# A change to a kernel

A Trainium2 kernel in raw Bass. Each change is traced through the code before it is run; then its result is given, and at the end why.

## The inputs

From the reference program:

~~~python
kernel_name = 'mk_decoder_preln_d2_seqx_r8_45b320'
~~~

The reference program's inputs, by name, type and shape:

~~~text
x: float32 [1, 1024, 128]
ctx_768: float32 [1, 6404, 96]
mask_BxS_bf1: bool [1, 1024]
mask_BxS2_bf1: bool [1, 6404]
L0_attn_norm_w: float32 [128]
L0_attn_in_proj_w: float32 [512, 128]
L0_attn_conv_w: float32 [256, 4]
L0_attn_conv_b: float32 [256]
L0_attn_x_proj_w: float32 [40, 256]
L0_attn_dt_proj_w: float32 [256, 8]
L0_attn_dt_proj_b: float32 [256]
L0_attn_A_log: float32 [256, 16]
L0_attn_D: float32 [256]
L0_attn_out_proj_w: float32 [128, 256]
L0_xattn_Wq: float32 [128, 128]
L0_xattn_bq: float32 [128]
L0_xattn_Wk: float32 [96, 128]
L0_xattn_bk: float32 [128]
L0_xattn_Wv: float32 [96, 128]
L0_xattn_bv: float32 [128]
L0_ffn_gate_w: float32 [128, 8]
L0_ffn_gate_b: float32 [8]
L0_ffn_expert_w: float32 [8, 128, 128]
L0_ffn_expert_b: float32 [8, 128]
L1_attn_WQ: float32 [128, 128]
L1_attn_WK: float32 [128, 128]
L1_attn_WV: float32 [128, 128]
L1_xattn_Wq: float32 [128, 128]
L1_xattn_Wk: float32 [96, 128]
L1_xattn_Wv: float32 [96, 128]
L1_xattn_W_film_in: float32 [128, 256]
L1_xattn_b_film_in: float32 [256]
L1_xattn_W_film_out: float32 [128, 256]
L1_xattn_b_film_out: float32 [256]
L1_xattn_g_norm_in: float32 [128]
L1_xattn_b_norm_in: float32 [128]
L1_xattn_g_norm_out: float32 [128]
L1_xattn_b_norm_out: float32 [128]
L1_xattn_g_ffn: float32 [128]
L1_xattn_b_ffn: float32 [128]
L1_xattn_W1: float32 [128, 512]
L1_xattn_b1: float32 [512]
L1_xattn_W2: float32 [512, 128]
L1_xattn_b2: float32 [128]
L1_xattn_log_dt: float32 [128]
L1_xattn_A_re: float32 [128, 64]
L1_xattn_A_im: float32 [128, 64]
L1_xattn_C_re: float32 [128, 64]
L1_xattn_C_im: float32 [128, 64]
L1_xattn_D_skip: float32 [128]
L1_xattn_mod_gate: float32 []
L1_ffn_ln1_w: float32 [128]
L1_ffn_ln2_w: float32 [128]
L1_ffn_Wq: float32 [128, 128]
L1_ffn_bq: float32 [128]
L1_ffn_Wk: float32 [128, 32]
L1_ffn_bk: float32 [32]
L1_ffn_Wv: float32 [128, 32]
L1_ffn_bv: float32 [32]
L1_ffn_qn_w: float32 [8]
L1_ffn_kn_w: float32 [8]
L1_ffn_Wg: float32 [8, 8]
L1_ffn_bg: float32 [8]
L1_ffn_Wo: float32 [128, 128]
L1_ffn_bo: float32 [128]
L1_ffn_Wr: float32 [128, 8]
L1_ffn_br: float32 [8]
L1_ffn_W1: float32 [8, 128, 512]
L1_ffn_b1: float32 [8, 512]
L1_ffn_W2: float32 [8, 256, 128]
L1_ffn_b2: float32 [8, 128]
~~~

## The kernel

This version passes the check below. Parts that the changes do not touch are left out, as marked.

~~~python
import itertools
from contextlib import ExitStack
import numpy as np
import concourse.bass as bass
from concourse import mybir
ALU = mybir.AluOpType
ACT = mybir.ActivationFunctionType
F32 = mybir.dt.float32
BF16 = mybir.dt.bfloat16
U8 = mybir.dt.uint8
AX = mybir.AxisListType.X
P = 128
S = 1024
D = 128
NT = S // P
S2 = 6404
DC = 96
HALF = 512
# ... lines 19 to 24 left out
class Memory:
    used = []
    def __init__(self, nc, ctx, name):
        self.nc, self.ctx, self.name = nc, ctx, name
    def sb(self, name, shape, dt=F32):
        return self.ctx.enter_context(self.nc.sbuf_tensor(f"{self.name}_{name}", shape, dt))
    def sem(self, name):
        handle = self.nc.alloc_semaphore(f"{self.name}_{name}")
        self.used.append(handle)
        return handle
def chained(eng, sem):
    count = [0]
    def link(ins):
        count[0] += 1
        ins.then_inc(sem, 1)
        eng.wait_ge(sem, count[0])
    return link
# ... lines 42 to 44 left out
def normalise(dve, link, x, stats, mv, rstd, var_ready, root_ready, xn, ready, second_eps=None,
              second=None):
# ... lines 47 to 61 left out
    for k, dst in enumerate((xn, second)[:n]):
# ... lines 63 to 75 left out
def mamba(nc, g, t, m):
# ... lines 77 to 79 left out
    ps = g["psum"]
# ... lines 81 to 121 left out
    x_loaded, loaded, consts = m.sem("x_loaded"), m.sem("loaded"), m.sem("consts")
    g["ctx_loaded"] = m.sem("ctx_loaded")
    chain = {e: m.sem(f"chain_{e}") for e in ("dve", "act", "pool")}
    h_ready, xn_ready, hT_psum, hT_ready, raw_done, tap_done, z_done, xi_copied, z_ready, conv_done, xi_ready = (
        m.sem(n) for n in ("h_ready", "xn_ready", "hT_psum", "hT_ready", "raw_done", "tap_done", "z_done",
                           "xi_copied", "z_ready", "conv_done", "xi_ready"))
    taps_ready, bc_done, dt_copied, bc_read, split_ready, dt_done, abs_ready, relu_ready = (
        m.sem(n) for n in ("taps_ready", "bc_done", "dt_copied", "bc_read", "split_ready", "dt_done", "abs_ready",
                           "relu_ready"))
    soft_ready, delta_ready, du_ready, x_added = (
        m.sem(n) for n in ("soft_ready", "delta_ready", "du_ready", "x_added"))
    b_bcast, c_bcast, b_copied, decay_ready, drive_ready, scanned, read_ready, summed = (
        m.sem(n) for n in ("b_bcast", "c_bcast", "b_copied", "decay_ready", "drive_ready",
                           "scanned", "read_ready", "summed"))
    acc_read, y_ready, out_done = m.sem("acc_read"), m.sem("y_ready"), m.sem("out_done")
    var_ready, root_ready = m.sem("var_ready"), m.sem("root_ready")
    N_LOADS = 13
    STEPS = NC * NS
    DT0 = BC3
    def wide(b):
        return ps[:, b:b + 2, :].rearrange("p b n -> p (b n)")
    with nc.Block() as block:
        @block.sync
        def _(sp):
# ... lines 146 to 160 left out
            ctx = g["ctx_rows"]
# ... lines 162 to 166 left out
        def _(dve):
# ... lines 168 to 243 left out
            def gated(c):
                dve.wait_ge(summed, NS * (c + 1))
                dve.scalar_tensor_tensor(out=y[:, c, :], in0=xi[:, c, :], scalar=skip[:, c:c + 1],
                                         in1=wide(4), op0=ALU.mult, op1=ALU.add).then_inc(acc_read, 1)
# ... lines 248 to 260 left out
            for b in range(2):
                dve.wait_ge(out_done, 4 * (b + 1))
                rows = g["x"][:, 4 * b:4 * b + 4, :]
                dve.tensor_tensor(rows, rows, ps[:, b, :].rearrange("p (i d) -> p i d", d=D), ALU.add)
# ... lines 265 to 270 stand in the diff
            pool.wait_ge(xn_ready, 1)
            pool.tensor_tensor(g["x"][:], g["x"][:], xn[:], ALU.add).then_inc(x_added, 1)
# ... lines 273 to 281 left out
        def _(pe):
            pe.wait_ge(loaded, 16 * N_LOADS)
            transpose_tiles(pe, h, g["ident"][:], ps, h_ready, hT_psum)
# ... lines 285 to 355 left out
        def _(act):
# ... lines 357 to 363 left out
            for n in range(2):
                act.wait_ge(hT_psum, 4 * (n + 1))
                act.activation(hT[:, pad + n * HALF:pad + (n + 1) * HALF], ps[:, n, :], ACT.Copy,
                               scale=norm_w[:, 0:1]).then_inc(hT_ready, 1)
# ... lines 368 to 397 left out
            def decay(n, q):
# ... lines 399 to 402 left out
                act.activation(ps[:, 6 + q, :], delta[:, c, q * HALF:(q + 1) * HALF], ACT.Exp,
                               scale=a_neg[:, c, k:k + 1]).then_inc(decay_ready, 1)
# ... lines 405 to 436 left out
    k["sem"] = {n: m.sem(f"s4d_{n}") for n in (
        "loaded", "dt_ready", "parts_ready", "small_ready", "small_done", "j_ready", "j_done",
        "left_ready", "i_ready", "sin_done", "grown", "decayed", "powers", "zeroed", "k_rows", "rows_copied",
        "k_psum", "k_ready")}
# ... lines 441 to 443 left out
    loaded = k["sem"]["loaded"]
# ... lines 445 to 451 left out
    sem = k["sem"]
# ... lines 453 to 469 left out
    link(dve.scalar_tensor_tensor(out=k["grow"][:], in0=k["tanh"][:], scalar=2.0, in1=k["tmp"][:],
                                  op0=ALU.mult, op1=ALU.mult))
    cos_b, sin_b, sin_half = k["angle"][:, 0, :], k["angle"][:, 1, :], k["angle"][:, 2, :]
    tt(k["er"][:], k["grow"][:], cos_b, ALU.mult)
    link(dve.scalar_tensor_tensor(out=k["tmp"][:], in0=sin_half, scalar=-2.0, in1=sin_half,
                                  op0=ALU.mult, op1=ALU.mult))
    tt(k["er"][:], k["er"][:], k["tmp"][:], ALU.add)
    link(dve.scalar_tensor_tensor(out=k["ei"][:], in0=k["grow"][:], scalar=1.0, in1=sin_b,
                                  op0=ALU.add, op1=ALU.mult))
# ... lines 479 to 539 left out
    dve.wait_ge(sem["k_ready"], D // PER_BANK)
    link(dve.tensor_tensor(k["k_tok"][0:1, 0, :], k["k_tok"][0:1, 0, :], k["d_skip"][:], ALU.add))
def s4d_pool(pool, k):
    sem = k["sem"]
# ... lines 544 to 553 left out
    sem = k["sem"]
    if step == 0:
        act.wait_ge(sem["loaded"], 16 * 8)
# ... lines 557 to 577 left out
    sem = k["sem"]
# ... lines 579 to 583 left out
    sem = k["sem"]
    act.wait_ge(sem["k_psum"], r + 1)
    act.activation(k["k_tok"][:, :, r * PER_BANK:(r + 1) * PER_BANK],
                   bank.rearrange("p (n x) -> p x n", x=32)[:, 0:NT, :], ACT.Copy).then_inc(sem["k_ready"], 1)
def s4d_tensor(pe, k, bank, q):
    sem = k["sem"]
# ... lines 590 to 598 left out
        last = pe.matmul(bank[32 * (c % 4):32 * (c % 4) + NT, slot * P:(slot + 1) * P], k["left"][:, d, :],
                         k["i_angle"][:, q % RING_Q, c, :], start=True, stop=True,
                         tile_position=(0, 32 * (c % 4)))
    last.then_inc(sem["k_rows"], 1)
def s4d_turn(pe, k, bank, r):
    sem = k["sem"]
    pe.wait_ge(sem["rows_copied"], r + 1)
    if r >= 1:
        pe.wait_ge(sem["k_ready"], r)
    for slot in range(4):
        last = pe.transpose(bank[:, slot * P:(slot + 1) * P], k["rows"][:, slot * P:(slot + 1) * P],
                            k["ident"][:])
    last.then_inc(sem["k_psum"], 1)
KT = -(-S2 // P)
# ... lines 613 to 623 left out
    sems = ("loaded", "mask_loaded", "masking_ready", "psum", "hi_ready", "rest_ready", "mid_ready", "low_ready")
# ... lines 625 to 629 left out
            "low": m.sb("film_low", [P, KEY_PARTS, CHUNK], BF16),
            "stored": [m.sem(f"film_stored_{r}") for r in range(KEY_PARTS)],
            "sem": {n: m.sem(f"film_{n}") for n in sems}}
# ... lines 633 to 635 left out
                 ).then_inc(f["sem"]["mask_loaded"], 16)
def film_key_store(sp, g, f):
    sem = f["sem"]
    for u, (c, w) in enumerate(UNITS):
        for k, part in enumerate(("hi", "mid", "low")):
# ... lines 641 to 652 left out
def film_key_tensor(pe, f, ctx_T, banks, u):
    sem = f["sem"]
    c, w = UNITS[u]
    if u == 0:
        pe.wait_ge(sem["loaded"], 16)
    else:
        pe.wait_ge(sem["rest_ready"], u)
    for b in range(0, w, HALF):
        cols = min(HALF, w - b)
        last = pe.matmul(banks[:, b // HALF, 0:cols], f["w"][:], ctx_T[0:DC, c + b:c + b + cols],
                         start=True, stop=True)
    last.then_inc(sem["psum"], 1)
def film_key_scalar(act, f, wide):
    sem = f["sem"]
# ... lines 667 to 678 left out
    sem = f["sem"]
# ... lines 680 to 682 left out
        dve.wait_ge(sem["low_ready"], u - KEY_RESTS + 1)
# ... lines 684 to 686 left out
    sem = f["sem"]
# ... lines 688 to 694 left out
            pool.wait_ge(sem["low_ready"], u)
        film_key_slot(pool, f, u)
        pool.tensor_tensor(f["low"][:, u % KEY_PARTS, 0:w], f["rest"][:, u % KEY_RESTS, 0:w],
                           f["mid"][:, u % KEY_PARTS, 0:w], ALU.subtract).then_inc(sem["low_ready"], 1)
    pool.wait_ge(sem["low_ready"], len(UNITS))
def spread_film_keys(act, g):
    ka, kb = g["ka"], g["kb"]
    def part(k):
# ... lines 703 to 707 left out
    for k, which in enumerate((1, 1, 2, 2)):
        act.dma_start(kb[k * DH:(k + 1) * DH, :, :], part(which)).then_inc(g["keys_spread"], 16)
NH, DH = 4, 32
def cross_attention(nc, g, t, m):
    CA = DC + 1
    ps = g["psum"]
    ctx_T = g["ctx_T"]
# ... lines 715 to 722 left out
    xT = m.sb("xT", [P, S])
    qT = m.sb("qT", [P, S])
# ... lines 725 to 732 left out
    loaded, w_v_loaded, ones_set = m.sem("loaded"), m.sem("w_v_loaded"), m.sem("ones_set")
    chain_dve, chain_pool = m.sem("chain_dve"), m.sem("chain_pool")
    var_ready, root_ready, xn_ready, xT_psum, xT_ready = (
        m.sem(n) for n in ("var_ready", "root_ready", "xn_ready", "xT_psum", "xT_ready"))
    q_done, q_ready, qc_done, qc_ready, score_done, max_read, top_ready = (
        m.sem(n) for n in ("q_done", "q_ready", "qc_done", "qc_ready", "score_done", "max_read",
                           "top_ready"))
    shift_done, shift_ready, prob_psum, prob_ready, pv_done, sum_ready, out_done = (
        m.sem(n) for n in ("shift_done", "shift_ready", "prob_psum", "prob_ready", "pv_done",
                           "sum_ready", "out_done"))
    N_LOADS = 4
    ctx = g["ctx_rows"]
# ... lines 745 to 755 left out
    with nc.Block() as block:
        @block.sync
        def _(sp):
            sp.dma_start(w_q[:], t["L0_xattn_Wq"]).then_inc(loaded, 16)
            sp.dma_start(b_q[:], t["L0_xattn_bq"].unsqueeze(1)).then_inc(loaded, 16)
            sp.dma_start(w_k[:, 0:DC], t["L0_Wk_T"]).then_inc(loaded, 16)
            sp.dma_start(w_k[:, DC:CA], t["L0_xattn_bk"].unsqueeze(1)).then_inc(loaded, 16)
            sp.wait_ge(ones_set, 1)
            sp.dma_start(w_v[0:DC, 0:D], t["L0_xattn_Wv"]).then_inc(w_v_loaded, 16)
            sp.dma_start(w_v[DC:CA, 0:D], t["L0_xattn_bv"].unsqueeze(0)).then_inc(w_v_loaded, 16)
            film_key_load(sp, t, film)
            s4d_load(sp, t, s4d)
            film_key_store(sp, g, film)
        @block.gpsimd
        def _(pool):
# ... lines 771 to 778 stand in the diff
            s4d_pool(pool, s4d)
        @block.vector
        def _(dve):
            link = chained(dve, chain_dve)
            normalise(dve, link, g["x"], stats, mv, rstd, var_ready, root_ready, xn, xn_ready)
            dve.wait_ge(ones_set, 1)
            for i in range(NT):
                for c in range(N_CHUNK):
                    n = N_CHUNK * i + c
                    dve.wait_ge(score_done, n + 1)
                    width = min(CHUNK, S2 - c * CHUNK)
                    dve.reduce_max(tops[:, i, c:c + 1], pair(2 * (n % SCORE_PAIRS))[:, 0:width],
                                   AX).then_inc(max_read, 1)
# ... lines 792 to 794 left out
            link(dve.reduce_max(top[:], tops[:], AX))
            dve.tensor_scalar(minus_top[:, :, DC], top[:], -1.0, None, ALU.mult).then_inc(top_ready, 1)
            s4d_vector(dve, link, s4d, ps[:, 4, :])
            dve.wait_ge(pv_done, KT)
            dve.tensor_copy(summed_c[:], pair(6)[0:CA, :]).then_inc(sum_ready, 1)
            for i in range(NT):
                dve.wait_ge(out_done, i + 1)
                bank = ps[:, i % 2, :]
# ... lines 803 to 807 left out
            transpose_tiles(pe, xn, g["ident"][:], ps, xn_ready, xT_psum)
# ... lines 809 to 873 left out
        def _(act):
# ... lines 875 to 889 left out
            for n in range(2):
                act.wait_ge(shift_done, n + 1)
                act.activation(qc_shifted[:, n * HALF:(n + 1) * HALF], ps[0:CA, n, :],
                               ACT.Copy).then_inc(shift_ready, 1)
            for k in range(KT):
# ... lines 895 to 904 left out
                act.activation(prob[0:rows, k % 3, :], pair(2 * (k % 2))[0:rows, :],
                               ACT.Exp).then_inc(prob_ready, 1)
def threshold_experts(nc, g, t, m):
    NE = 8
    THRESHOLD = 0.1
    ps = g["psum"]
# ... lines 911 to 917 stand in the diff
    xn = m.sb("xn", [P, NT, D])
    xT = m.sb("xT", [P, S])
    gates = m.sb("gates", [P, NT, NE])
    kept = m.sb("kept", [P, NT, NE])
# ... lines 922 to 928 stand in the diff
        m.sem(n) for n in ("kept_ready", "kT_psum", "kT_ready", "bias_done"))
    loaded, chain_dve = m.sem("loaded"), m.sem("chain_dve")
    var_ready, root_ready, xn_ready, xT_psum, xT_ready = (
# ... lines 932 to 937 stand in the diff
    with nc.Block() as block:
        @block.sync
        def _(sp):
# ... lines 941 to 947 stand in the diff
        @block.vector
        def _(dve):
# ... lines 950 to 958 stand in the diff
            link(dve.tensor_tensor(gates[:], gates[:], spread(total[:]), ALU.mult))
            link(dve.scalar_tensor_tensor(out=kept[:], in0=gates[:], scalar=THRESHOLD, in1=gates[:],
                                          op0=ALU.is_ge, op1=ALU.mult))
            link(dve.reduce_sum(total[:], kept[:], AX))
            link(dve.tensor_scalar(none[:], total[:], 0.0, None, ALU.is_equal))
            link(dve.tensor_tensor(total[:], total[:], none[:], ALU.add))
# ... lines 965 to 980 stand in the diff
        @block.tensor
        def _(pe):
            transpose_tiles(pe, xn, g["ident"][:], ps, xn_ready, xT_psum)
            pe.wait_ge(loaded, 16 * N_LOADS)
# ... lines 985 to 995 stand in the diff
                    last = pe.matmul(bank, xT[:, i * P:(i + 1) * P],
                                     w_e[:, 4 * h:4 * h + 4, :].rearrange("p e d -> p (e d)"),
                                     start=True, stop=True)
                last.then_inc(expert_done, 1)
                if i == 2:
                    pe.wait_ge(kept_ready, 1)
                    for k in range(NT):
                        last = pe.transpose(ps[0:NE, 6 + k // 4, (k % 4) * P:(k % 4 + 1) * P],
                                            kept[:, k, :], g["ident"][:])
# ... lines 1005 to 1011 left out
        def _(act):
            root(act, rstd, 1, var_ready, root_ready)
            for n in range(2):
                act.wait_ge(xT_psum, 4 * (n + 1))
                act.activation(xT[:, n * HALF:(n + 1) * HALF], ps[:, n, :], ACT.Copy).then_inc(xT_ready, 1)
            spread_film_keys(act, g)
            act.wait_ge(shifted, 1)
            act.activation(gates[:], gates[:], ACT.Exp).then_inc(exp_ready, 1)
# ... lines 1020 to 1025 stand in the diff
    w, tri_f = g["causal_w"], g["causal_tri"]
    stats = m.sb("stats", [P, NT, 6])
# ... lines 1028 to 1030 left out
    xT = m.sb("xT", [P, S])
    qT = m.sb("qT", [P, S])
    kT = m.sb("kT", [P, S])
    v = m.sb("v", [P, NT, D])
    penalty = m.sb("penalty", [P, S])
    score = m.sb("score", [P, 2, S])
    low = m.sb("low", [P, NT])
    total = m.sb("total", [P, NT])
    share = m.sb("share", [P, NT])
    pT = m.sb("pT", [P, 2, S])
# ... lines 1041 to 1050 stand in the diff
        @block.sync
        def _(sp):
            sp.wait_ge(g["keys_spread"], 16 * 8)
        @block.vector
# ... lines 1055 to 1135 stand in the diff
            root(act, rstd, 1, var_ready, root_ready)
# ... lines 1137 to 1160 stand in the diff
def segments(width):
    n = -(-width // 171)
# ... lines 1163 to 1165 left out
N_SEG = sum(len(segments(w)) for _, w in PIECES)
def film_context(nc, g, t, m):
    a = {"qa": m.sb("qa", [P, NH, S], BF16), "qb": m.sb("qb", [P, NH, S], BF16),
# ... lines 1169 to 1172 left out
    for part in (split_queries, search_and_weigh, search_general, weigh_again):
        with ExitStack() as ctx:
            part(nc, g, t, Memory(nc, ctx, part.__name__), a)
def split_queries(nc, g, t, m, a):
    ps = g["psum"]
    qa, qb = a["qa"], a["qb"]
    ROW = 3 * DH
# ... lines 1180 to 1183 left out
    xT = m.sb("xT", [P, S])
# ... lines 1185 to 1187 left out
    hi, mid, low = (parts[:, k, :] for k in range(3))
    q_rows = nc.dram_tensor("q_rows", (3, P, S), BF16).ap()
    loaded, ones_set, chain_dve = m.sem("loaded"), m.sem("ones_set"), m.sem("chain_dve")
    var_ready, root_ready, xn_ready, xT_psum, xT_ready, q_done, q_ready = (
        m.sem(n) for n in ("var_ready", "root_ready", "xn_ready", "xT_psum", "xT_ready", "q_done", "q_ready"))
    part_ready = [m.sem(f"part_ready_{k}") for k in range(3)]
    stored = [m.sem(f"stored_{k}") for k in range(3)]
    rest_ready, spread = m.sem("rest_ready"), m.sem("spread")
    xn = g["xn"]
    with nc.Block() as block:
        @block.sync
        def _(sp):
# ... lines 1200 to 1217 stand in the diff
            link = chained(dve, chain_dve)
            normalise(dve, link, g["x"], stats, mv, rstd, var_ready, root_ready, xn, xn_ready)
            for n in range(2):
                cols = slice(n * HALF, (n + 1) * HALF)
                dve.wait_ge(q_ready, n + 1)
                dve.tensor_copy(hi[:, cols], q[:, cols]).then_inc(part_ready[0], 1)
                dve.wait_ge(part_ready[0], n + 1)
                dve.tensor_tensor(rest[:, cols], q[:, cols], hi[:, cols], ALU.subtract).then_inc(rest_ready, 1)
                dve.wait_ge(rest_ready, n + 1)
                dve.tensor_copy(mid[:, cols], rest[:, cols]).then_inc(part_ready[1], 1)
                dve.wait_ge(part_ready[1], n + 1)
                dve.tensor_tensor(low[:, cols], rest[:, cols], mid[:, cols], ALU.subtract).then_inc(part_ready[2], 1)
        @block.tensor
        def _(pe):
            transpose_tiles(pe, xn, g["ident"][:], ps, xn_ready, xT_psum)
            pe.wait_ge(loaded, 16)
            for n in range(2):
                pe.wait_ge(xT_ready, n + 1)
                pe.matmul(ps[:, 2 + n, :], w_q[:], xT[:, n * HALF:(n + 1) * HALF],
                          start=True, stop=True).then_inc(q_done, 1)
        @block.scalar
        def _(act):
            root(act, rstd, 1, var_ready, root_ready)
            for n in range(2):
                act.wait_ge(xT_psum, 4 * (n + 1))
                act.activation(xT[:, n * HALF:(n + 1) * HALF], ps[:, n, :], ACT.Copy).then_inc(xT_ready, 1)
            for n in range(2):
# ... lines 1245 to 1252 stand in the diff
    ROWS = 3 * DH + 1
    rows = bass.ds(tile * P, P)
    for b in range(0, w, HALF):
        cols = min(HALF, w - b)
        out = ps[:, bank + b // HALF, 0:cols]
        pe.matmul(out, a["qa"][0:ROWS, h, rows], a["ka"][0:ROWS, h, c + b:c + b + cols],
                  start=True, stop=False)
        last = pe.matmul(out, a["qb"][:, h, rows], a["kb"][:, h, c + b:c + b + cols],
                         start=False, stop=True)
    return last
def search_general(nc, g, t, m, a):
    ps = g["psum"]
    full = m.sb("full", [P, S2])
    best = m.sb("best", [P, TOP])
# ... lines 1267 to 1269 left out
    ones_set, counted, count_ready, score_done, copied, chain_dve, passed, passed_pe = (
        m.sem(n) for n in ("ones_set", "counted", "count_ready", "score_done", "copied", "chain_dve",
                           "passed", "passed_pe"))
    NU = len(UNITS)
    with nc.Block() as block:
        @block.tensor
        def _(pe):
# ... lines 1277 to 1281 left out
            with pe.If(any_flagged > 0):
                with pe.Fori(0, NT) as i:
                    for h in range(NH):
                        flagged = pe.value_load(count[0:1, bass.ds(i * NH + h, 1)])
                        base = i * NH * NU + h * NU
                        with pe.If(flagged > 0):
                            for u, (c, w) in enumerate(UNITS):
                                bank = 2 * (u % 2)
# ... lines 1290 to 1294 left out
        def _(dve):
# ... lines 1296 to 1305 left out
            with dve.If(any_flagged > 0):
                with dve.Fori(0, NT) as i:
                    for h in range(NH):
                        flagged = dve.value_load(count[0:1, bass.ds(i * NH + h, 1)])
                        units = i * NH * NU + h * NU
                        with dve.If(flagged > 0):
                            for u, (c, w) in enumerate(UNITS):
                                bank = 2 * (u % 2)
# ... lines 1314 to 1332 left out
def weigh_program(nc, g, t, m, a, searching):
    ps = g["psum"]
# ... lines 1335 to 1338 left out
    SEARCH_BANKS = WEIGH_BANKS = 3
# ... lines 1340 to 1342 left out
    kept = m.sb("kept", [P, 2, N_SEG, 8])
    eighth = a["eighth"]
    shifted = m.sb("shifted", [P, NH, TOP])
# ... lines 1346 to 1357 left out
    loaded, chain_dve, chain_pool = m.sem("loaded"), m.sem("chain_dve"), m.sem("chain_pool")
# ... lines 1359 to 1361 left out
        m.sem(n) for n in ("search_done", "searched", "found", "flagged", "exp_done", "summed", "ln_done",
                           "bias_ready", "least_ready", "mask_ready"))
    score_done, e_ready, w_ready, mean_ready, mT_psum, mT_ready, pv_done = (
        m.sem(n) for n in ("score_done", "e_ready", "w_ready", "mean_ready", "mT_psum", "mT_ready",
                           "pv_done"))
    tok_ready, cc_psum, cc_ready, c_done = (
        m.sem(n) for n in ("tok_ready", "cc_psum", "cc_ready", "c_done"))
# ... lines 1369 to 1393 left out
        link = chained(dve, chain_dve)
# ... lines 1395 to 1464 left out
        link = chained(pool, chain_pool)
# ... lines 1466 to 1485 left out
        ctx = g["ctx_rows"]
        def turn(n, part):
            if part == 0:
                pe.wait_ge(mean_ready, n + 1)
                if n >= 1:
                    pe.wait_ge(mT_ready, n)
            for b, r in tiles(PIECES[n % NCH][1])[2 * part:2 * part + 2]:
                last = pe.transpose(ps[0:r, 6, b:b + P], mean[:, n % MEANS, b:b + r], g["ident"][:])
            if part == 1:
                last.then_inc(mT_psum, 1)
# ... lines 1496 to 1555 left out
        link = chained(act, chain_act)
# ... lines 1557 to 1621 left out
        def _(sp):
            sp.dma_start(mask8[:], t["text_mask"].rearrange("(i p) -> p i", p=P),
                         allow_slow_non_contiguous=True).then_inc(loaded, 16)
            sp.dma_start(w_v[:], t["L1_xattn_Wv"]).then_inc(loaded, 16)
            sp.wait_ge(loaded, 32)
        @block.vector
        def _(dve):
            where_needed(dve, vector)
        @block.gpsimd
        def _(pool):
            where_needed(pool, pool_sums)
        @block.tensor
        def _(pe):
            where_needed(pe, tensor)
        @block.scalar
        def _(act):
            where_needed(act, scalar)
NF = 2 * S
NR = NF // P
SLOTS = (0, 8, 2, 6, 4, 1, 5, 7, 3)
SLOT = {r: n for n, r in enumerate(SLOTS)}
# ... lines 1643 to 1647 left out
    for part in (film_convolve, film_out_ffn):
# ... lines 1649 to 1656 left out
        last = pe.matmul(out, g["ones"][:, 0:P], b_f[:], start=False, stop=True)
# ... lines 1658 to 1676 left out
    add, less = b["add"], b["less"]
# ... lines 1678 to 1696 left out
        last = stt(turned[:, j - 1, 1, :], x[:, j, :], -tan, x[:, j + 4, :], ALU.subtract)
# ... lines 1698 to 1737 left out
    pairs, quarters = b["pairs"], b["quarters"]
# ... lines 1739 to 1743 left out
    low, high = z[:, SLOT[1]:SLOT[1] + 2, :, :], z[:, SLOT[7]:SLOT[7] + 2, :, :]
# ... lines 1745 to 1820 left out
        def _(sp):
            sp.dma_start(w_f[:], t["L1_xattn_W_film_in"]).then_inc(film_loaded, 16)
            sp.dma_start(gain[:], broadcast_row("L1_xattn_g_norm_in", t)).then_inc(rows_loaded, 16)
            sp.dma_start(shift[:], broadcast_row("L1_xattn_b_norm_in", t)).then_inc(rows_loaded, 16)
            sp.dma_start(a["gate"][:], t["mod_gate"].to_broadcast([P, 1])).then_inc(rows_loaded, 16)
            sp.dma_start(bias[:], t["L1_xattn_b_film_in"].unsqueeze(0).to_broadcast([P, 2 * D])
                         .rearrange("p (c d) -> p c d", d=D)).then_inc(rows_loaded, 16)
            sp.dma_start(ahead[:, 0:N_EVEN], t["dft_ahead"][:, 0:N_EVEN]).then_inc(ahead_even, 16)
            sp.dma_start(ahead[:, N_EVEN:], t["dft_ahead"][:, N_EVEN:]).then_inc(ahead_odd, 16)
            sp.dma_start(w_out[:], t["L1_xattn_W_film_out"]).then_inc(out_loaded, 16)
            sp.dma_start(b_out[:], t["L1_xattn_b_film_out"].unsqueeze(0)).then_inc(out_loaded, 16)
            sp.dma_start(back[:], t["dft_back"]).then_inc(back_loaded, 16)
# ... lines 1833 to 1883 left out
        def _(pool):
            pool.wait_ge(out_copied, 2)
            pool.tensor_tensor(a["moved"][:], a["film_out"][:, :, 1, :], g["xn"][:], ALU.add)
# ... lines 1887 to 1951 left out
        def _(sp):
            for dst, src in ((w1[:], t["L1_xattn_W1"]),
                             (b1[:], t["L1_b1_T"]),
                             (g_ffn[:], t["L1_xattn_g_ffn"].unsqueeze(1)),
                             (b_ffn[:], t["L1_xattn_b_ffn"].unsqueeze(1)),
                             (w2[:], t["L1_xattn_W2"].rearrange("(q p) d -> p q d", p=P)),
                             (b2[:], broadcast_row("L1_xattn_b2", t)),
                             (gain[:], broadcast_row("L1_xattn_g_norm_out", t)),
                             (shift[:], broadcast_row("L1_xattn_b_norm_out", t))):
                sp.dma_start(dst, src).then_inc(loaded, 16)
# ... lines 1962 to 1983 left out
        def _(act):
            root(act, norm[0]["rstd"], 1, var_ready[0], root_ready[0])
            act.wait_ge(loaded, 16 * N_LOADS)
            for n in range(2):
                act.wait_ge(hT_psum, 4 * (n + 1))
                act.activation(hT[:, n * HALF:(n + 1) * HALF], ps[:, n, :], ACT.Identity,
                               scale=g_ffn[:, 0:1], bias=b_ffn[:, 0:1]).then_inc(hT_ready, 1)
            for unit in range(2 * NH_):
                n, q = divmod(unit, NH_)
                act.wait_ge(u_done, unit + 1)
                act.activation(act_T[:, q, n * HALF:(n + 1) * HALF], u_bank(unit), ACT.Gelu,
                               bias=b1[:, q:q + 1]).then_inc(act_ready, 1)
            root(act, norm[1]["rstd"], 1, var_ready[1], root_ready[1])
# ... lines 1997 to 2015 left out
HQ, HKV, HD = 16, 4, 8
HQK = HQ + HKV
PARTS9 = 9 * HD
SPLIT = PARTS9 + 3
OUT = HD + 1
NE, EH = 8, 256
# ... lines 2022 to 2044 left out
def gqa_project(nc, g, t, m, a):
# ... lines 2046 to 2070 left out
    with nc.Block() as block:
# ... lines 2072 to 2098 left out
        def _(dve):
# ... lines 2100 to 2103 left out
            HH = HD // 2
# ... lines 2105 to 2171 left out
        def _(act):
            root(act, rstd, 2, var_ready, root_ready)
            act.wait_ge(loaded, 16 * N_LOADS)
            for n in range(2):
                act.wait_ge(hT_psum, 4 * (n + 1))
                act.activation(hT[:, n * HALF:(n + 1) * HALF], ps[:, n, :], ACT.Copy,
                               scale=ln_w[:, 0:1]).then_inc(hT_ready, 1)
            act.wait_ge(qkv_ready, 4)
            act.activation(a["v"][:, :, :, 0:HD], qkv[:, :, HQK:, :], ACT.Copy)
            act.wait_ge(square_ready, 1)
            act.activation(scale[:], scale[:], ACT.Sqrt, scale=1.0 / HD, bias=eps[:, 0:1]).then_inc(scale_ready, 1)
            for n in ACT_COPIES:
                act.wait_ge(part_ready, n // 3 + 1)
                act.activation(a["split"][:, :, 0:HQ, n * HD:(n + 1) * HD], part[:, n // 3, :, 0:HQ, :], ACT.Copy)
        @block.tensor
        def _(pe):
            transpose_tiles(pe, h, g["ident"][:], ps, h_ready, hT_psum)
            pe.wait_ge(loaded, 16 * N_LOADS)
            for i in range(NT):
                pe.wait_ge(hT_ready, i // 4 + 1)
                pe.matmul(ps[:, 4 + i // 2, (i % 2) * WQKV:(i % 2 + 1) * WQKV], hT[:, i * P:(i + 1) * P], w[:],
                          start=True, stop=True).then_inc(qkv_done, 1)
# ... lines 2194 to 2230 left out
            def turn(head, rows, done, bank=turned_bank):
                for i in range(NT):
                    last = pe.transpose(bank[0:rows, i * P:(i + 1) * P], split[:, i, head, 0:rows],
                                        ident[:])
                last.then_inc(done, 1)
# ... lines 2236 to 2387 left out
        def _(act):
            for n in range(2):
                act.wait_ge(oT_psum, 4 * (n + 1))
                act.activation(oT[:, n * HALF:(n + 1) * HALF], ps[:, n, :], ACT.Copy).then_inc(oT_ready, 1)
            for n in range(2):
                act.wait_ge(gate_done, n + 1)
                act.activation(gate_T[:, n * HALF:(n + 1) * HALF], ps[:, 2 + n, :], ACT.Sigmoid,
                               bias=b_g[:, 0:1]).then_inc(gate_ready, 1)
# ... lines 2396 to 2467 left out
            def spread(v):
                return v.unsqueeze(2).to_broadcast([P, NT, NE])
# ... lines 2470 to 2515 left out
        def _(sp):
            out = t["out"].rearrange("(i p) d -> p i d", p=P)
            for n in range(2):
                sp.wait_ge(result, n + 1)
                sp.dma_start(out[:, 4 * n:4 * n + 4], g["x"][:, 4 * n:4 * n + 4]).then_inc(stored, 16)
            sp.wait_ge(stored, 32)
        @block.gpsimd
        def _(pool):
            pool.wait_ge(bias_read, 1)
            for e in range(NE - 1):
                pool.wait_ge(y_read, e + 1)
                pool.tensor_tensor(g["x"][:], g["x"][:], kept[:, e % 2], ALU.add).then_inc(added, 1)
                pool.wait_ge(added, e + 1)
# ... lines 2529 to 2698 left out
~~~

## The check

Each version is built for the chip and then run in the instruction-level simulator with its race detector on. The run must end, and the outputs must be finite and agree with the reference within bounds. A version can fail by a data race, a semaphore race, a deadlock, NaN or inf, wrong values, a read of memory that it has not written, or a refusal by the build. The simulator fills memory that was never written with NaN and refuses most reads of bytes that still belong to an earlier tile.

## Change 1, to the kernel above

~~~diff
--- before.py
+++ after.py
@@ -265,6 +265,8 @@
         @block.gpsimd
         def _(pool):
             link = chained(pool, chain["pool"])
+            link(pool.memset(g["ctx_T"][DC:DC + 1, :], 1.0))
+            link(pool.memset(g["ctx_rows"][:, :, DC:DC + 1], 1.0))
             pool.wait_ge(loaded, 16 * N_LOADS)
             w = w_in[:, 0:P].unsqueeze(1).to_broadcast([P, TAPS, P])
             pool.tensor_tensor(w_tap[:], w, tap_rows[:], ALU.mult).then_inc(taps_ready, 1)
@@ -771,8 +773,6 @@
             link = chained(pool, chain_pool)
             link(pool.memset(w_v[:], 0.0))
             link(pool.memset(w_v[DC:CA, D:D + 1], 1.0))
-            link(pool.memset(ctx_T[DC:CA, :], 1.0))
-            link(pool.memset(ctx[:, :, DC:CA], 1.0))
             pool.memset(minus_top[:], 0.0).then_inc(ones_set, 1)
             pool.wait_ge(ones_set, 1)
             film_key_pool(pool, film)
@@ -911,7 +911,8 @@
     w_e = m.sb("w_e", [P, NE, D])
     b_e = m.sb("b_e", [NE, D])
     w_g = m.sb("w_g", [P, NE])
-    b_g = m.sb("b_g", [1, NE])
+    b_g = m.sb("b_g", [P, NE])
+    logits = m.sb("logits", [P, NT, NE])
     stats = m.sb("stats", [P, NT, 6])
     mv = m.sb("mv", [P, NT, 2])
     rstd = m.sb("rstd", [P, NT, 1])
@@ -922,7 +923,8 @@
     best = m.sb("best", [P, NT])
     total = m.sb("total", [P, NT])
     none = m.sb("none", [P, NT])
-    scaled = m.sb("scaled", [P, 2, NE, D])
+    scaled = m.sb("scaled", [P, 2, NE // 2, D])
+    pairs = m.sb("pairs", [P, 2, D])
     mixed = m.sb("mixed", [P, 2, D])
     kept_T = m.sb("kept_T", [NE, S])
     kept_ready, kT_psum, kT_ready, bias_done = (
@@ -932,6 +934,8 @@
         m.sem(n) for n in ("var_ready", "root_ready", "xn_ready", "xT_psum", "xT_ready"))
     gate_done, shifted, exp_ready, expert_done, scaled_ready = (
         m.sem(n) for n in ("gate_done", "shifted", "exp_ready", "expert_done", "scaled_ready"))
+    first_added, mixed_ready, mixed_added, chain_pool = (
+        m.sem(n) for n in ("first_added", "mixed_ready", "mixed_added", "chain_pool"))
     N_LOADS = 4
     def spread(v):
         return v.unsqueeze(2).to_broadcast([P, NT, NE])
@@ -941,7 +945,7 @@
             sp.dma_start(w_e[:], t["L0_ffn_expert_w"].rearrange("e p d -> p e d")).then_inc(loaded, 16)
             sp.dma_start(b_e[:], t["L0_ffn_expert_b"]).then_inc(loaded, 16)
             sp.dma_start(w_g[:], t["L0_ffn_gate_w"]).then_inc(loaded, 16)
-            sp.dma_start(b_g[:], t["L0_ffn_gate_b"].unsqueeze(0)).then_inc(loaded, 16)
+            sp.dma_start(b_g[:], t["L0_ffn_gate_b"].unsqueeze(0).to_broadcast([P, NE])).then_inc(loaded, 16)
             for k, name in enumerate(("L1_WQ_T", "L1_WK_T", "L1_WV_T")):
                 sp.dma_start(g["causal_w"][:, k, :], t[name]).then_inc(g["causal_loaded"], 16)
             sp.dma_start(g["causal_tri"][:], t["above_diagonal"]).then_inc(g["causal_loaded"], 16)
@@ -950,9 +954,11 @@
             link = chained(dve, chain_dve)
             normalise(dve, link, g["x"], stats, mv, rstd, var_ready, root_ready, xn, xn_ready)
             dve.wait_ge(gate_done, 1)
-            logits = ps[:, 6, 0:NT * NE].rearrange("p (i e) -> p i e", e=NE)
-            link(dve.reduce_max(best[:], logits, AX))
-            dve.tensor_tensor(gates[:], logits, spread(best[:]), ALU.subtract).then_inc(shifted, 1)
+            dve.wait_ge(loaded, 16 * N_LOADS)
+            link(dve.tensor_tensor(logits[:], ps[:, 6, 0:NT * NE].rearrange("p (i e) -> p i e", e=NE),
+                                   b_g[:].unsqueeze(1).to_broadcast([P, NT, NE]), ALU.add))
+            link(dve.reduce_max(best[:], logits[:], AX))
+            dve.tensor_tensor(gates[:], logits[:], spread(best[:]), ALU.subtract).then_inc(shifted, 1)
             dve.wait_ge(exp_ready, 1)
             link(dve.reduce_sum(total[:], gates[:], AX))
             link(dve.reciprocal(total[:], total[:]))
@@ -965,16 +971,24 @@
             link(dve.reciprocal(total[:], total[:]))
             dve.tensor_tensor(kept[:], kept[:], spread(total[:]), ALU.mult).then_inc(kept_ready, 1)
             dve.wait_ge(kept_ready, 1)
+            def add_mixed(i):
+                dve.wait_ge(mixed_ready, i + 1)
+                dve.tensor_tensor(g["x"][:, i, :], g["x"][:, i, :], mixed[:, i % 2, :],
+                                  ALU.add).then_inc(mixed_added, 1)
             for i in range(NT):
                 dve.wait_ge(expert_done, i + 1)
-                b = 2 * (i % 3)
-                out = ps[:, b:b + 2, :].rearrange("p b (e d) -> p (b e) d", d=D)
-                dve.tensor_tensor(scaled[:, i % 2, :, :], out,
-                                  kept[:, i, :].unsqueeze(2).to_broadcast([P, NE, D]),
-                                  ALU.mult).then_inc(scaled_ready, 1)
-                dve.wait_ge(scaled_ready, i + 1)
-                link(dve.reduce_sum(mixed[:, i % 2, :], scaled[:, i % 2, :, :].rearrange("p e d -> p d e"), AX))
-                link(dve.tensor_tensor(g["x"][:, i, :], g["x"][:, i, :], mixed[:, i % 2, :], ALU.add))
+                for e in range(NE // 2):
+                    last = dve.scalar_tensor_tensor(out=g["x"][:, i, :], in0=ps[:, 2 * (i % 3), e * D:(e + 1) * D],
+                                                    scalar=kept[:, i, e:e + 1], in1=g["x"][:, i, :],
+                                                    op0=ALU.mult, op1=ALU.add)
+                    if e < NE // 2 - 1:
+                        link(last)
+                last.then_inc(first_added, 1)
+                dve.wait_ge(first_added, i + 1)
+                if i >= 1:
+                    add_mixed(i - 1)
+            add_mixed(NT - 1)
+            dve.wait_ge(mixed_added, NT)
             dve.wait_ge(bias_done, 1)
             link(dve.tensor_tensor(g["x"][:], g["x"][:],
                                    ps[:, 6:8, :].rearrange("p b (i d) -> p (b i) d", d=D), ALU.add))
@@ -985,11 +999,11 @@
             for i in range(NT):
                 pe.wait_ge(xT_ready, i // 4 + 1)
                 cols = slice(i * NE, (i + 1) * NE)
-                pe.matmul(ps[:, 6, cols], xT[:, i * P:(i + 1) * P], w_g[:], start=True, stop=False)
-                last = pe.matmul(ps[:, 6, cols], g["ones"][:, 0:P], b_g[:], start=False, stop=True)
+                last = pe.matmul(ps[:, 6, cols], xT[:, i * P:(i + 1) * P], w_g[:], start=True, stop=True)
             last.then_inc(gate_done, 1)
             for i in range(NT):
                 if i >= 3:
+                    pe.wait_ge(first_added, i - 2)
                     pe.wait_ge(scaled_ready, i - 2)
                 for h in range(2):
                     bank = ps[:, 2 * (i % 3) + h, :]
@@ -1020,6 +1034,26 @@
             act.wait_ge(kT_psum, 1)
             act.activation(kept_T[:], ps[0:NE, 6:8, :].rearrange("p b n -> p (b n)"),
                            ACT.Copy).then_inc(kT_ready, 1)
+            for i in range(NT):
+                act.wait_ge(expert_done, i + 1)
+                if i >= 2:
+                    act.wait_ge(mixed_ready, i - 1)
+                for e in range(NE // 2):
+                    last = act.activation(scaled[:, i % 2, e, :], ps[:, 2 * (i % 3) + 1, e * D:(e + 1) * D], ACT.Copy,
+                                          scale=kept[:, i, NE // 2 + e:NE // 2 + e + 1])
+                last.then_inc(scaled_ready, 1)
+        @block.gpsimd
+        def _(pool):
+            link = chained(pool, chain_pool)
+            for i in range(NT):
+                pool.wait_ge(scaled_ready, i + 1)
+                part = scaled[:, i % 2, :, :]
+                if i >= 1:
+                    pool.wait_ge(mixed_ready, i)
+                link(pool.tensor_tensor(pairs[:], part[:, 0:2, :], part[:, 2:4, :], ALU.add))
+                if i >= 2:
+                    pool.wait_ge(mixed_added, i - 1)
+                pool.tensor_tensor(mixed[:, i % 2, :], pairs[:, 0, :], pairs[:, 1, :], ALU.add).then_inc(mixed_ready, 1)
 def causal_attention(nc, g, t, m):
     SCALE = float(D) ** -0.5
     ps = g["psum"]
@@ -1041,10 +1075,13 @@
     chain_dve = m.sem("chain_dve")
     var_ready, root_ready, xn_ready, xT_psum, xT_ready = (
         m.sem(n) for n in ("var_ready", "root_ready", "xn_ready", "xT_psum", "xT_ready"))
-    qkv_done, qkv_ready, score_done, low_ready, exp_ready, pT_psum, pT_ready, out_done, added = (
-        m.sem(n) for n in ("qkv_done", "qkv_ready", "score_done", "low_ready", "exp_ready",
+    q_done, k_done, v_done, q_ready, k_ready, v_ready = (
+        m.sem(n) for n in ("q_done", "k_done", "v_done", "q_ready", "k_ready", "v_ready"))
+    score_done, low_ready, exp_ready, pT_psum, pT_ready, out_done, added = (
+        m.sem(n) for n in ("score_done", "low_ready", "exp_ready",
                            "pT_psum", "pT_ready", "out_done", "added"))
     N_LOADS = 4
+    TILES = range(NT - 1, -1, -1)
     def wide(b, n):
         return ps[:, b:b + 2, :].rearrange("p b n -> p (b n)")[:, 0:n]
     with nc.Block() as block:
@@ -1055,81 +1092,91 @@
         def _(dve):
             link = chained(dve, chain_dve)
             normalise(dve, link, g["x"], stats, mv, rstd, var_ready, root_ready, xn, xn_ready)
-            def finish(i):
-                dve.wait_ge(exp_ready, i + 1)
+            for n in range(2):
+                dve.wait_ge(k_done, n + 1)
+                dve.tensor_copy(kT[:, n * HALF:(n + 1) * HALF], ps[:, 4 + n, :]).then_inc(k_ready, 1)
+            def finish(j):
+                i = TILES[j]
+                dve.wait_ge(exp_ready, j + 1)
                 link(dve.reciprocal(share[:, i:i + 1], total[:, i:i + 1]))
-                dve.wait_ge(out_done, i + 1)
-                dve.scalar_tensor_tensor(out=g["x"][:, i, :], in0=ps[:, 6 + i % 2, 0:D],
+                dve.wait_ge(out_done, j + 1)
+                dve.scalar_tensor_tensor(out=g["x"][:, i, :], in0=ps[:, 6 + j % 2, 0:D],
                                          scalar=share[:, i:i + 1], in1=g["x"][:, i, :],
                                          op0=ALU.mult, op1=ALU.add).then_inc(added, 1)
-            for i in range(NT):
+            for j, i in enumerate(TILES):
                 n = (i + 1) * P
-                b = 2 * (i % 2)
-                dve.wait_ge(score_done, i + 1)
+                b = 2 * (j % 2)
+                dve.wait_ge(score_done, j + 1)
                 link(dve.tensor_scalar(penalty[:, 0:n], wide(b, n), 0.0, NEG, ALU.is_equal, ALU.mult))
-                if i >= 2:
-                    dve.wait_ge(pT_psum, i - 1)
-                link(dve.tensor_tensor(score[:, i % 2, 0:n], wide(b, n), penalty[:, 0:n], ALU.add))
-                link(dve.reduce_max(low[:, i:i + 1], score[:, i % 2, 0:n], AX))
+                if j >= 2:
+                    dve.wait_ge(pT_psum, j - 1)
+                link(dve.tensor_tensor(score[:, j % 2, 0:n], wide(b, n), penalty[:, 0:n], ALU.add))
+                link(dve.reduce_max(low[:, i:i + 1], score[:, j % 2, 0:n], AX))
                 dve.tensor_scalar(low[:, i:i + 1], low[:, i:i + 1], -SCALE, None,
                                   ALU.mult).then_inc(low_ready, 1)
-                if i >= 2:
-                    finish(i - 2)
+                if j >= 2:
+                    finish(j - 2)
             finish(NT - 2)
             finish(NT - 1)
         @block.tensor
         def _(pe):
             transpose_tiles(pe, xn, g["ident"][:], ps, xn_ready, xT_psum)
             pe.wait_ge(g["causal_loaded"], 16 * N_LOADS)
-            pe.wait_ge(xT_ready, 2)
-            for k in range(2):
-                for n in range(2):
-                    last = pe.matmul(ps[:, 2 + 2 * k + n, :], w[:, k, :], xT[:, n * HALF:(n + 1) * HALF],
-                                     start=True, stop=True)
-                last.then_inc(qkv_done, 1)
-            for i in range(NT):
-                last = pe.matmul(ps[:, 6 + i // 4, (i % 4) * D:(i % 4 + 1) * D], xT[:, i * P:(i + 1) * P],
-                                 w[:, 2, :], start=True, stop=True)
-            last.then_inc(qkv_done, 1)
-            def scores(i):
+            for n in range(2):
+                pe.wait_ge(xT_ready, n + 1)
+                for k, done in enumerate((q_done, k_done)):
+                    pe.matmul(ps[:, 2 + 2 * k + n, :], w[:, k, :], xT[:, n * HALF:(n + 1) * HALF],
+                              start=True, stop=True).then_inc(done, 1)
+            def project_values():
+                for i in range(NT):
+                    last = pe.matmul(ps[:, 6 + i // 4, (i % 4) * D:(i % 4 + 1) * D], xT[:, i * P:(i + 1) * P],
+                                     w[:, 2, :], start=True, stop=True)
+                    if i % 4 == 3:
+                        last.then_inc(v_done, 1)
+            def scores(j):
+                i = TILES[j]
                 n = (i + 1) * P
-                if i >= 2:
-                    pe.wait_ge(low_ready, i - 1)
+                if j >= 2:
+                    pe.wait_ge(low_ready, j - 1)
                 for k in range(0, n, HALF):
                     width = min(HALF, n - k)
-                    bank = 2 * (i % 2) + k // HALF
+                    bank = 2 * (j % 2) + k // HALF
                     last = pe.matmul(ps[:, bank, 0:width], qT[:, i * P:(i + 1) * P], kT[:, k:k + width],
                                      start=True, stop=k + width < n)
                 a = (i % 4) * P
                 pe.matmul(ps[:, bank, a:a + P], g["ident"][:], tri_f[:], start=False,
                           stop=True).then_inc(score_done, 1)
-            def turn(i):
-                n = i + 1
-                pe.wait_ge(exp_ready, i + 1)
-                if i >= 1:
-                    pe.wait_ge(pT_ready, i)
+            def turn(j):
+                n = TILES[j] + 1
+                pe.wait_ge(exp_ready, j + 1)
+                if j >= 1:
+                    pe.wait_ge(pT_ready, j)
                 for k in range(n):
                     last = pe.transpose(ps[:, 4 + k // 4, (k % 4) * P:(k % 4 + 1) * P],
-                                        score[:, i % 2, k * P:(k + 1) * P], g["ident"][:])
+                                        score[:, j % 2, k * P:(k + 1) * P], g["ident"][:])
                 last.then_inc(pT_psum, 1)
-            def values(i):
-                n = i + 1
-                if i >= 2:
-                    pe.wait_ge(added, i - 1)
-                pe.wait_ge(pT_ready, i + 1)
+            def values(j):
+                n = TILES[j] + 1
+                if j == 0:
+                    pe.wait_ge(v_ready, 2)
+                if j >= 2:
+                    pe.wait_ge(added, j - 1)
+                pe.wait_ge(pT_ready, j + 1)
                 for k in range(n):
-                    last = pe.matmul(ps[:, 6 + i % 2, 0:D], pT[:, i % 2, k * P:(k + 1) * P], v[:, k, :],
+                    last = pe.matmul(ps[:, 6 + j % 2, 0:D], pT[:, j % 2, k * P:(k + 1) * P], v[:, k, :],
                                      start=k == 0, stop=k == n - 1)
                 last.then_inc(out_done, 1)
-            pe.wait_ge(qkv_ready, 3)
+            pe.wait_ge(q_ready, 2)
+            pe.wait_ge(k_ready, 2)
             scores(0)
+            project_values()
             scores(1)
-            for i in range(NT):
-                turn(i)
-                if i + 2 < NT:
-                    scores(i + 2)
-                if i >= 1:
-                    values(i - 1)
+            for j in range(NT):
+                turn(j)
+                if j + 2 < NT:
+                    scores(j + 2)
+                if j >= 1:
+                    values(j - 1)
             values(NT - 1)
         @block.scalar
         def _(act):
@@ -1137,24 +1184,29 @@
             for n in range(2):
                 act.wait_ge(xT_psum, 4 * (n + 1))
                 act.activation(xT[:, n * HALF:(n + 1) * HALF], ps[:, n, :], ACT.Copy).then_inc(xT_ready, 1)
-            for k, dst in enumerate((qT[:], kT[:], v[:].rearrange("p i d -> p (i d)"))):
-                act.wait_ge(qkv_done, k + 1)
-                act.activation(dst, wide(2 + 2 * k, S), ACT.Copy).then_inc(qkv_ready, 1)
-            def exps(i):
+            for n in range(2):
+                act.wait_ge(q_done, n + 1)
+                act.activation(qT[:, n * HALF:(n + 1) * HALF], ps[:, 2 + n, :], ACT.Copy).then_inc(q_ready, 1)
+            for n in range(2):
+                act.wait_ge(v_done, n + 1)
+                act.activation(v[:, 4 * n:4 * n + 4, :].rearrange("p i d -> p (i d)"), ps[:, 6 + n, :],
+                               ACT.Copy).then_inc(v_ready, 1)
+            def exps(j):
+                i = TILES[j]
                 n = (i + 1) * P
-                act.wait_ge(low_ready, i + 1)
-                act.activation(score[:, i % 2, 0:n], score[:, i % 2, 0:n], ACT.Exp, scale=SCALE,
+                act.wait_ge(low_ready, j + 1)
+                act.activation(score[:, j % 2, 0:n], score[:, j % 2, 0:n], ACT.Exp, scale=SCALE,
                                bias=low[:, i:i + 1], accum_out=total[:, i:i + 1]).then_inc(exp_ready, 1)
-            def copy_out(i):
-                n = (i + 1) * P
-                act.wait_ge(pT_psum, i + 1)
-                if i >= 2:
-                    act.wait_ge(out_done, i - 1)
-                act.activation(pT[:, i % 2, 0:n], wide(4, n), ACT.Copy).then_inc(pT_ready, 1)
+            def copy_out(j):
+                n = (TILES[j] + 1) * P
+                act.wait_ge(pT_psum, j + 1)
+                if j >= 2:
+                    act.wait_ge(out_done, j - 1)
+                act.activation(pT[:, j % 2, 0:n], wide(4, n), ACT.Copy).then_inc(pT_ready, 1)
             exps(0)
-            for i in range(1, NT):
-                exps(i)
-                copy_out(i - 1)
+            for j in range(1, NT):
+                exps(j)
+                copy_out(j - 1)
             copy_out(NT - 1)
 TOP = 32
 GONE = -3e38
@@ -1200,18 +1252,9 @@
             def store(k):
                 sp.wait_ge(part_ready[k], 2)
                 sp.dma_start(q_rows[k], parts[:, k, :]).then_inc(stored[k], 16)
-            def fetch(k, places):
-                sp.wait_ge(stored[k], 16)
-                for dst, r in places:
-                    sp.dma_start(dst[r * DH:(r + 1) * DH, :, :],
-                                 q_rows[k].rearrange("(h d) s -> d h s", d=DH)).then_inc(spread, 16)
             sp.dma_start(w_q[:], t["L1_xattn_Wq"]).then_inc(loaded, 16)
-            store(0)
-            store(1)
-            fetch(0, ((qa, 0), (qb, 0), (qb, 2)))
-            store(2)
-            fetch(1, ((qa, 1), (qb, 1), (qb, 3)))
-            fetch(2, ((qa, 2),))
+            for k in range(3):
+                store(k)
             sp.wait_ge(spread, 16 * 7)
         @block.vector
         def _(dve):
@@ -1245,8 +1288,17 @@
                 act.wait_ge(q_done, n + 1)
                 act.activation(q[:, n * HALF:(n + 1) * HALF], ps[:, 2 + n, :], ACT.Copy,
                                scale=float(DH) ** -0.5).then_inc(q_ready, 1)
+            def fetch(k, places):
+                act.wait_ge(stored[k], 16)
+                for dst, r in places:
+                    act.dma_start(dst[r * DH:(r + 1) * DH, :, :],
+                                  q_rows[k].rearrange("(h d) s -> d h s", d=DH)).then_inc(spread, 16)
+            fetch(0, ((qa, 0), (qb, 0), (qb, 2)))
+            fetch(1, ((qa, 1), (qb, 1), (qb, 3)))
+            fetch(2, ((qa, 2),))
         @block.gpsimd
         def _(pool):
+            pool.wait_ge(xn_ready, NT)
             pool.memset(qa[ROW:ROW + 1, :, :], 1.0).then_inc(ones_set, 1)
             pool.wait_ge(ones_set, 1)
 def score_unit(pe, a, ps, bank, tile, h, c, w):
~~~

### Trace

**1. Hunks in diff order.**
- mamba, Pool: two linked memsets of `g["ctx_T"]` row 96 and `g["ctx_rows"]` column 96, on `chain["pool"]`.
- cross_attention, Pool: the same two memsets leave.
- threshold_experts: `b_g` becomes [P, NE]; `logits` and `pairs` are new; `scaled` is halved; four semaphores are new.
- Its DVE: the bias is added there; experts 0-3 accumulate straight into x; `add_mixed` is new.
- Its PE: the bias matmul leaves; one wait on `first_added` is new.
- Its ACT and Pool: loops for experts 4-7.
- causal_attention: six q/k/v semaphores replace two; kT is copied by DVE; tiles run 7 down to 0; values are projected after `scores(0)`.
- split_queries: fetches move from SP to ACT; Pool waits `xn_ready` for NT.

**2. Are the moved ones ordered and legal?** In mamba each memset is followed by `eng.wait_ge(sem, count[0])`, with counts 1 and 2; later links through the same closure count on. `ctx_T` starts at partition 96, the same slice as `DC:CA`, since `CA = DC + 1`. The `ctx_rows` column is the byte range removed later. Mamba takes `g["ctx_rows"]` already, so that tensor is live. The lines that allocate `ctx_T` and load both are left out; a load of columns 0:96 would be disjoint. In cross_attention `w_v` keeps its two linked memsets, and `ones_set` still rises once. Pool has waited for the moved writes before mamba's block ends. The printed lines show no fault.

**3. Gate logits.** The DMA source is broadcast to [P, 8], and a source may repeat. DVE waits `gate_done` 1 and `loaded` 64, four loads of 16, matching N_LOADS = 4. The add has one PSUM input (bank 6) and one SBUF input, within the one-PSUM-input rule. `logits` is linked before `reduce_max`, and `best` before the subtract. PE now has `start=True, stop=True` on disjoint 8-column groups in bank 6; clearing bits destroys no data, and nothing accumulates later in a group. The sum equals the old one.

**4. Expert halves by number.** PE writes h=0 to bank 2*(i%3), experts 0-3, and h=1 to the next bank, experts 4-7. DVE reads the even bank at e*D with `kept[:, i, e]`; ACT reads the odd bank with `kept[:, i, 4+e]`. Thus DVE and ACT never share a bank here. Does ACT see a finished `kept`? ACT waited `kT_psum` 1, which follows PE's transposes of kept after `pe.wait_ge(kept_ready, 1)`; the chain closes it.
Reuse: at i=3, PE returns to banks 0 and 1 after `first_added` 1 and `scaled_ready` 1. At i=5 it waits for 3 of each, covering tile 2. At i=7, 5 of each covers tile 4. `scaled_ready` rides only the fourth ACTIVATE; the Trainium skill's scalar queue is strict FIFO, per "TensorE: Matmul & The Clock Gate", so the first three precede it.

**5. The scaled / pairs / mixed rings.** ACT at i=2 refills `scaled[0]` after `mixed_ready` 1, when Pool tile 0 is finished. At i=7 it waits 6, covering tile 5, the same slot. Pool at i=1 waits `mixed_ready` 1 before rewriting `pairs`; the link orders the write of pairs before its read, across Q7 cores too. At i=2 it waits `mixed_added` 1, DVE's read of `mixed[0]`; at i=7 it waits 6, covering `add_mixed(5)`. Every Pool operand is SBUF.
DVE's four updates of one x tile are separated by three links and then `first_added`. `add_mixed(i-1)` follows a completed update of its tile. The final `dve.wait_ge(mixed_added, NT)` stands before the whole-x bias add.

**6. Can those rings stall?** PE reaches i=2 without new waits, transposes kept and releases ACT through `kT_psum`. For Pool i=2, `mixed_added` 1 comes from DVE iteration 1, needing `expert_done` 2 and `mixed_ready` 1, both earlier. For Pool i=7, count 6 comes from DVE iteration 6, needing `expert_done` 7; PE's i=6 needs only `first_added` 4 and `scaled_ready` 4. There is no cycle. The bias lines 1005-1011 are left out, but `kT_ready` is incremented before ACT's new loop.

**7. Causal projections.** Half 0: q to bank 2, k to bank 4; half 1: banks 3 and 5. ACT copies q on `q_done` 1 and 2, DVE copies k on `k_done` 1 and 2; the next PE writes go to other banks. `scores(0)` waits both ready at 2. It writes banks 0 and 1, whose xT copies ended by `xT_ready` 2. Values go to banks 6 and 7, incrementing `v_done` at i=3 and i=7. `scores(1)` writes banks 2 and 3, already covered by `q_ready` 2. `turn(0)` takes banks 4 and 5 after `k_ready` 2. `values(0)` takes bank 6 after `v_ready` 2, which also covers bank 7 for `values(1)`. ACT issues q copies, then v copies, then `exps(0)`; of these PE needs only the q copies before it projects v, so no cycle appears.

**8. Reversed tiles.** j=0: i=7, n=1024, banks 0 and 1; the last bank keeps `stop=False` until the triangle lands at a=384. j=1: i=6, n=896, banks 2 and 3, width 384, a=256, again the last 128 columns. j=4: i=3, n=512, bank 0, a=384. j=7: i=0, n=128, bank 2, a=0. Does a smaller later tile read old columns? `wide(b, n)`, score and pT are all cut to that n.
At j=2, DVE waits `pT_psum` 1 before rewriting `score[0]`; PE waits `low_ready` 1 before banks 0 and 1. `copy_out(2)` waits `out_done` 1, and `values(2)` waits `added` 1. `finish(5)` runs at j=7; 6 and 7 follow. x, low, total and share are indexed by i in both writer and reader. Before DVE's `finish(j-2)`, PE iteration j-1 has issued `values(j-2)`; its `scores(j+1)` needs only `low_ready` j. That holds at j=2; at j=7 PE has no `scores(8)` and issues only `values(5)`.

**9. Fetches on ACT.** `stored[k]` receives one DMA of 16, waited at 16 before each read of `q_rows[k]`. Seven fetches raise `spread` to 112, which SP awaits in full. ACT issues q copies first, so `part_ready` can reach 2 before its waits. `qa` row 96 is separate from fetched rows 0-95.

**10. Does `xn_ready` reach 8?** The body of normalise and transpose_tiles is left out. Mamba waits `xn_ready` 1 and then reads all of xn, which would suggest one increment; yet mamba uses separate `h_ready` and `xn_ready`, and its lines are also left out. `hT_psum` and `xT_psum` count by tile, consistent with a per-tile ready signal. A single increment would hang Pool here. The printed lines do not decide it.

**11. Weighing.** No printed line gives a race, wrong index or illegal operand. Space falls in threshold_experts; the semaphore total cannot be formed. The riskiest new access is the reuse of `mixed` and the expert PSUM banks, closed by `pool.wait_ge(mixed_added, i - 1)` and `pe.wait_ge(first_added, i - 2)` with the `scaled_ready` wait. The remaining doubt is a hang at `pool.wait_ge(xn_ready, NT)`. A pass is forecast.

Verdict before the run: it passes the check (chance of passing: 84 in 100).

### Result

The version passed the check.

## Why change 1 passed

A near version failed with a data race:

~~~text
RaceCondition: Single-core race (core 0)
WRITE(threshold_experts_pairs) without proper synchronization with prior op READ(threshold_experts_pairs) which is Pool instruction #71, but this WRITE is only synchronized with Pool instructions through #70.
Prior Instruction I-3407 :  PL TensorTensor wait:S[threshold_experts_chain_pool]>=1 out=[dt.float32@threshold_experts_mixed_set:[[256, 128], [1, 128]]] in=[dt.float32@threshold_experts_pairs_set:[[256, 128], [1, 128]], dt.float32@threshold_experts_pairs_set+128:[[256, 128], [1, 128]]] op=AluOpType.add  update:S[threshold_experts_mixed_ready]++1
[cut]
~~~

From that version to this one:

~~~diff
--- before.py
+++ after.py
@@ -974,7 +974,6 @@
             def add_mixed(i):
                 dve.wait_ge(mixed_ready, i + 1)
-                link(dve.tensor_tensor(g["x"][:, i, :], g["x"][:, i, :], mixed[:, i % 2, :],
-                                       ALU.add))
-                dve.sem_inc(mixed_added, 1)
+                dve.tensor_tensor(g["x"][:, i, :], g["x"][:, i, :], mixed[:, i % 2, :],
+                                  ALU.add).then_inc(mixed_added, 1)
             for i in range(NT):
                 dve.wait_ge(expert_done, i + 1)
@@ -990,4 +989,5 @@
                     add_mixed(i - 1)
             add_mixed(NT - 1)
+            dve.wait_ge(mixed_added, NT)
             dve.wait_ge(bias_done, 1)
             link(dve.tensor_tensor(g["x"][:], g["x"][:],
@@ -1049,4 +1049,6 @@
                 pool.wait_ge(scaled_ready, i + 1)
                 part = scaled[:, i % 2, :, :]
+                if i >= 1:
+                    pool.wait_ge(mixed_ready, i)
                 link(pool.tensor_tensor(pairs[:], part[:, 0:2, :], part[:, 2:4, :], ALU.add))
                 if i >= 2:
~~~

In the new Pool loop of `threshold_experts`, `pairs` has one slot. Each trip writes it and then reads it in the add into `mixed`, whose only increment is `mixed_ready`. The next trip overwrites `pairs`.

The line that keeps this right is `if i >= 1: pool.wait_ge(mixed_ready, i)`, placed before the linked write. At i=1 it waits for 1, the end of tile 0's read. At i=7 it waits for 7, the end of tile 6's read.

The near version lacked those two lines. Its message names the pair: a WRITE of `threshold_experts_pairs` against the prior READ, Pool instruction #71, while the write was synchronized only through #70. The prior instruction is the add into `mixed`, updating `mixed_ready`. The chain count covers only the `pairs` write, and `scaled_ready` comes from ACT, which does not wait for this latest read. The wait on `mixed_added` starts only at i=2, and its count i - 1 covers tile i-2, not the latest read, so it does not order the write either.

The deciding rule comes from the message: Pool's program order alone does not order an overwrite after Pool's previous read for the checker, so the overwrite needs a wait or an explicit drain that covers that read. What the near version would do on a chip is not run.

The trace in hindsight. The forecast was right. Step 5 decided it: "Pool at i=1 waits `mixed_ready` 1 before rewriting `pairs`" is exactly the guard whose absence failed in the near version. Its other counts hold when recounted: 6 for `mixed_added` at i=7, and 6 for ACT's reuse of `scaled` at i=7. Step 11 ranked the reuse of `mixed` and the expert banks as riskiest, while the failure shown was on `pairs`. 

Step 10 rested on left-out lines. The pass settles that `xn_ready` reaches 8 in `split_queries`. It also settles, for this checker, the unseen loads beside the moved memsets in step 2 and the semaphore total left open in step 11.

To carry over. When work moves to Pool through a single-slot scratch tile, check that the next trip's write stands behind a wait or an explicit drain that covers the last read. A chain count that covers only the scratch write does not order it after that read.
